# A change to a kernel

A Trainium2 kernel in raw Bass. Each change is traced through the code before it is run; then its result is given, and at the end why.

## The inputs

From the reference program:

~~~python
kernel_name = 'mk_flamingo_gated_d2_seqx_r4_c89df9'
~~~

The reference program's inputs, by name, type and shape:

~~~text
x: float32 [8, 112, 512]
ctx_512: float32 [8, 375, 128]
g_xattn: float32 [2]
g_ffn: float32 [2]
L0_xattn_Wq: float32 [2048, 512]
L0_xattn_w_kc_q: float32 [16, 128, 384]
L0_xattn_w_kc_kv: float32 [16, 128, 128]
L0_xattn_W_qr: float32 [16, 384, 64]
L0_xattn_W_kr: float32 [16, 128, 64]
L0_xattn_Wo: float32 [512, 2048]
L0_ffn_w1: float32 [2048, 512]
L0_ffn_b1: float32 [2048]
L0_ffn_w2: float32 [512, 2048]
L0_ffn_b2: float32 [512]
L1_xattn_Wq: float32 [2048, 512]
L1_xattn_w_kc_q: float32 [16, 128, 384]
L1_xattn_w_kc_kv: float32 [16, 128, 128]
L1_xattn_W_qr: float32 [16, 384, 64]
L1_xattn_W_kr: float32 [16, 128, 64]
L1_xattn_Wo: float32 [512, 2048]
L1_ffn_W0: float32 [2048, 512]
L1_ffn_bias0: float32 [2048]
L1_ffn_W1: float32 [512, 2048]
L1_ffn_bias1: float32 [512]
~~~

## The kernel

This version passes the check below. Parts that the changes do not touch are left out, as marked.

~~~python
from contextlib import ExitStack
import concourse.bass as bass
from concourse import mybir
ALU = mybir.AluOpType
ACT = mybir.ActivationFunctionType
AX_X = mybir.AxisListType.X
F32 = mybir.dt.float32
F16 = mybir.dt.float16
BF16 = mybir.dt.bfloat16
ds = bass.ds
P = 128
B, S, D = 8, 112, 512
L, DC = 375, 128
H, K, DCQ, R = 16, 128, 384, 64
F = 2048
T = B * S
NT = T // P
HALF = T // 2
LC, LP = 3, L // 3
LPAD = L + 1
DK = D // P
QK = DCQ // P
FK = F // P
PAIRS = H // 2
ABS_W = 512
N_ABS = 2 * D * F // (P * ABS_W)
WC = 4
W_SCALE = 64.0
M_SCALE = 1024.0
P_SCALE = 2.0 ** 14
KV_SCALE = 64.0
MAGIC = 1.5 * 2.0 ** 23
EPS = 1e-5
TURN, SCORES, EXPS, NORM = ("T",), ("X",), ("E",), ("N",)
def ropes(u, *blocks):
    return [("B", u, j) for j in blocks]
TENSOR = ([
    [TURN, SCORES, ("A", 2), ("S", 0), ("K", 2), *ropes(2, 0, 1)],
    [TURN, SCORES, ("A", 3), ("S", 1), ("K", 3), *ropes(2, 2)],
    [TURN, SCORES, *ropes(3, 0, 1), ("S", 2), ("K", 4), *ropes(3, 2)],
    [TURN, SCORES, ("S", 3), ("K", 5), ("C", 1), ("U", 0)],
    [TURN, SCORES, ("A", 0), ("G", 0), ("S", 4), ("K", 6), *ropes(0, 0, 1)],
    [TURN, SCORES, ("A", 1), ("S", 5), ("K", 7), ("R", 0), *ropes(0, 2)],
    [TURN, SCORES, *ropes(1, 0, 1), ("S", 6), ("K", 0), *ropes(1, 2)],
# ... lines 45 to 57 stand in the diff
    [TURN, EXPS, ("A", 3), ("S", 1), ("K", 3), ("V", 1)],
    [TURN, ("S", 2), EXPS, ("K", 4), ("H", 0)],
    [TURN, ("S", 3), EXPS, ("K", 5), ("H", 1), ("C", 1), ("U", 0)],
    [TURN, EXPS, ("A", 0), ("S", 4), ("K", 6), ("V", 2)],
    [TURN, EXPS, ("A", 1), ("S", 5), ("K", 7), ("R", 0), ("V", 3)],
    [TURN, ("S", 6), EXPS, ("K", 0)],
# ... lines 64 to 73 stand in the diff
])
VECTOR = ([
    [SCORES, TURN, NORM, ("A", 2), ("S", 0), *ropes(2, 0, 1)],
    [SCORES, TURN, NORM, ("A", 3), ("S", 1), *ropes(2, 2)],
    [SCORES, *ropes(3, 0, 1), TURN, ("S", 2), *ropes(3, 2), NORM],
    [SCORES, TURN, ("S", 3), NORM, ("L", 0), ("C", 1), ("U", 0)],
    [("L", 1), SCORES, TURN, NORM, ("A", 0), ("G", 0), ("S", 4), *ropes(0, 0, 1)],
    [SCORES, TURN, NORM, ("A", 1), ("S", 5), ("R", 0), *ropes(0, 2)],
    [SCORES, *ropes(1, 0, 1), TURN, ("S", 6), *ropes(1, 2), NORM],
# ... lines 83 to 92 stand in the diff
])
GPSIMD = ([
    [NORM, ("K", 2), *ropes(2, 1)],
    [NORM, ("K", 3), *ropes(2, 2)],
    [*ropes(3, 1, 2), NORM, ("K", 4)],
    [NORM, ("K", 5)],
    [NORM, ("K", 6), *ropes(0, 1)],
    [NORM, ("K", 7), *ropes(0, 2)],
    [*ropes(1, 1, 2), NORM, ("K", 0)],
    [NORM, ("K", 1)],
], [
    [NORM, ("K", 2)], [NORM, ("K", 3)], [NORM, ("K", 4)], [NORM, ("K", 5)],
    [NORM, ("K", 6)], [NORM, ("K", 7)], [NORM, ("K", 0)], [NORM, ("K", 1)],
])
MARKS = ("X", "T", "E", "N", "H", "L", "V")
SPLIT_KINDS = ("A", "C", "U", "M", "Q", "R")
def flamingo(nc, x_d, out_d, w, tab):
    with ExitStack() as ctx:
# ... lines 111 to 117 left out
        xnT = sb("xnT", [P, 2, DK, T], F16)
# ... lines 119 to 130 left out
        rinv = sb("rinv", [P, 2, 2], F32)
        SCRATCH = 17152
        arena = sb("arena", [P, 22528], F32)
        scratch = sb("scratch", [P, SCRATCH], F32)
# ... lines 135 to 209 left out
        def load_pair(sp, layer, q, free=None):
            order = ("qr", "kcq", "wq") if layer == 1 or free is not None else ("wq", "kcq", "qr")
# ... lines 212 to 253 left out
        def norm_apply(dve, m, t, x):
# ... lines 255 to 257 left out
            nc.vector.tensor_scalar(xn_sb[:, t % 2, :], x[:, t, :], n_mv[:, t, 0:1],
                                    n_rstd[:, t:t + 1], ALU.subtract,
                                    ALU.mult).then_inc(m.normed, 1)
# ... lines 261 to 268 left out
        def norm_high(act, m, t, bank):
            act.wait_ge(m.turned, t + 1)
            nc.scalar.activation(xnT[:, 0, :, t * P:(t + 1) * P],
                                 ps[:, bank, :].rearrange("p (c n) -> p c n", c=DK),
                                 ACT.Copy).then_inc(m.high, 1)
        def norm_low(dve, m, t, bank):
            dve.wait_ge(m.high, t + 1)
            nc.vector.tensor_tensor(xnT[:, 1, :, t * P:(t + 1) * P],
                                    ps[:, bank, :].rearrange("p (c n) -> p c n", c=DK),
                                    xnT[:, 0, :, t * P:(t + 1) * P],
                                    ALU.subtract).then_inc(m.low, 1)
# ... lines 280 to 309 left out
        def start_gpsimd(pool):
# ... lines 311 to 327 left out
            for b in range(0, B, 2):
                nc.gpsimd.tensor_tensor(kvn[0:LP, b:b + 2], kvn[0:LP, b:b + 2],
                                        kvt[0:LP, b:b + 2], ALU.add).then_inc(kv_roped, 1)
# ... lines 331 to 350 left out
        def kv_turn(pe, b):
# ... lines 352 to 355 left out
            for c in range(LC):
                last = nc.tensor.transpose(ps[:, 6 + b % 2, c * LP:(c + 1) * LP],
                                           kvn[0:LP, b, c, :], ident[0:LP, 0:LP])
            last.then_inc(kv_turned, 1)
        def kv_halves(act, b):
            act.wait_ge(kv_turned, b + 1)
            nc.scalar.activation(kvT[:, 0, b * L:(b + 1) * L], ps[:, 6 + b % 2, 0:L],
                                 ACT.Copy).then_inc(kv_high, 1)
        def kvn_high(act, b):
            act.wait_ge(kv_roped, b // 2 + 1)
            nc.scalar.activation(kvn_hi[0:LP, b:b + 2], kvn[0:LP, b:b + 2], ACT.Copy,
                                 scale=KV_SCALE).then_inc(kvn_halved, 1)
        def kvn_low(dve, b):
            dve.wait_ge(kvn_halved, b // 2 + 1)
            nc.vector.scalar_tensor_tensor(
                kvn_lo[0:LP, b:b + 2].rearrange("p b c d -> p (b c d)"),
                kvn[0:LP, b:b + 2].rearrange("p b c d -> p (b c d)"), KV_SCALE,
                kvn_hi[0:LP, b:b + 2].rearrange("p b c d -> p (b c d)"),
                ALU.mult, ALU.subtract).then_inc(kvn_split, 1)
        def kv_lows(dve, b):
            dve.wait_ge(kv_high, b + 1)
            nc.vector.tensor_tensor(kvT[:, 1, b * L:(b + 1) * L], ps[:, 6 + b % 2, 0:L],
                                    kvT[:, 0, b * L:(b + 1) * L],
                                    ALU.subtract).then_inc(kv_low, 1)
        asum = stat[:, 216:248]
        w_absed = sem("ternary_weights_abs")
# ... lines 382 to 391 stand in the diff
            split_order = [g for g in order if g[0] in SPLIT_KINDS]
            NS = len(split_order)
            split_at = {g: i for i, g in enumerate(split_order)}
            tag = f"l{layer}"
            raw = raw_sems[layer]
# ... lines 397 to 400 left out
            group_out = sem(f"{tag}_group_out")
# ... lines 402 to 414 left out
            turn_high = sem(f"{tag}_transposed_high")
            turn_out = sem(f"{tag}_transposed_out")
# ... lines 417 to 421 left out
            def nth_group(q, g):
                return nth(q, NG, at[g]) + (NG if g in this else 0)
# ... lines 424 to 432 left out
            def runs(p, g):
                if g[0] == "S":
                    return is_batch(batch(p, g[1], 3)[0])
                return is_batch(pair_of(p, g))
            def pair_of(p, g):
                return p if g in this or (g[0] == "K" and g[1] >= 2) else p + 1
            def bank(p, g):
                return ps[:, bank_of[g], :]
            def sums_ps(s):
                return bank(0, ("S", s))[:, 0:2 * S].rearrange("p (h n) -> p h n", h=2)
            def wait_bank(eng, p, g):
                here = [x for x in groups if bank_of[x] == bank_of[g]]
                i = here.index(g) - 1
                while True:
                    it = p if i >= 0 else p - 1
                    if isinstance(it, int) and it < -1:
                        return
                    if runs(it, here[i]):
                        break
                    i -= 1
                last = here[i]
                if last[0] == "S":
                    pair, s = batch(it, last[1], 3)
# ... lines 456 to 461 stand in the diff
                .rearrange("p (c n) -> p c n", c=LC)
            scores_ps = ps[:, 0:2, :]
            c_scale = 1.0 if layer == 0 else 1.0 / M_SCALE
            def pieces(p, g):
                kind, n = g[0], g[1]
                src = bank(p, g)
                if kind == "A":
                    return src[:, 0:HALF], qhk_hi[:, n % 2, :], qhk_lo[:, n % 2, :], 1.0 / W_SCALE
                if kind in ("C", "Q"):
# ... lines 471 to 473 left out
                if kind == "R":
                    return src[:, 0:2 * R], wkr_hi, wkr_lo, W_SCALE
                return src, mq_hi, mq_lo, M_SCALE
            with nc.Block() as block:
                @block.sync
                def _(sp):
                    if layer == 0:
                        start_sync(sp)
                    with sp.Fori(1, PAIRS) as q:
                        def free(n):
                            if n == "qr":
                                sp.wait_ge(group_done, nth_group(q - 1, ("R", 0)))
                            elif n in ("kckv", "wo"):
                                sp.wait_ge(group_done, nth_group(q - 1, last_u))
                            elif layer == 0:
                                sp.wait_ge(split_lo, nth(q - 1, 2, 0 if n == "wq" else 1))
                            else:
                                sp.wait_ge(group_done,
                                           nth_group(q - 1, ("M" if n == "wq" else "W", 0)))
                        load_pair(sp, layer, q, free)
                @block.tensor
                def _(pe):
                    def scores(p, s):
                        pe.wait_ge(group_out, nth_group(p, ("C" if layer == 0 else "Q",
# ... lines 498 to 502 left out
                        for i, (a, b) in enumerate(((qr_hi, kr_hi), (qr_hi, kr_lo), (qr_lo, kr_hi))):
                            for hh in range(2):
                                rows = slice(hh * R, (hh + 1) * R)
                                last = nc.tensor.matmul(scores_ps[:, hh, 0:L], a[rows, s, :],
# ... lines 507 to 509 left out
                    def keys(p, g):
                        q, b = pair_of(p, g), g[1]
                        wait_bank(pe, p, g)
                        pe.wait_ge(group_out, nth_group(q, ("R", 0)))
# ... lines 514 to 520 left out
                    def turn(p, s):
                        pe.wait_ge(prob_done, nth(p, B, s))
                        pe.wait_ge(turn_out, nth(p, B, s))
                        for c in range(LC):
                            for hh in range(2):
                                last = nc.tensor.transpose(
                                    turn_ps[0:LP, c, hh * S:(hh + 1) * S],
                                    prob[0:S, s % 2, hh, c * LP:(c + 1) * LP], ident[0:S, 0:S])
                        last.then_inc(turn_done, 1)
                    def weigh(it, slot):
                        p, s = batch(it, slot, 3)
                        pe.wait_ge(turn_out, nth(p, B, s) + 1)
                        if layer == 0 and isinstance(p, int) and p == 0:
                            pe.wait_ge(kvn_split, s // 2 + 1)
                        wait_bank(pe, it, ("S", slot))
                        for c in range(LC):
                            cols = slice(c * 2 * S, (c + 1) * 2 * S)
                            for i, (kv, pr) in enumerate(((kvn_hi, probT_hi), (kvn_hi, probT_lo),
                                                          (kvn_lo, probT_hi))):
                                last = nc.tensor.matmul(bank(it, ("S", slot))[:, 0:2 * S],
                                                        kv[0:LP, s, c, :],
                                                        pr[0:LP, s % 2, cols],
# ... lines 543 to 554 stand in the diff
                        kind, n = g[0], g[1]
                        if kind == "S":
                            weigh(p, n)
                            return
                        if kind == "K":
                            keys(p, g)
# ... lines 561 to 567 stand in the diff
                            pe.wait_ge(split_lo, nth(q, 2, 0))
                            cols = slice((n // 2) * HALF, (n // 2 + 1) * HALF)
                            last = three(out[:, 0:HALF],
# ... lines 571 to 583 stand in the diff
                            j = g[2]
                            last = three(out[:, 0:HALF],
                                         [lambda c, v=v: v[:, hh, j * P:(j + 1) * P]
                                          for v in (kcq_hi, kcq_lo)],
                                         [lambda c, v=v: v[:, n % 2, :]
                                          for v in (qhk_hi, qhk_lo)], 1)
                        if kind == "C":
                            pe.wait_ge(rope_add, nth(q, 8, 4 * n + 3))
                            pe.wait_ge(group_out, nth_group(q, ("G", 0)))
                            for c in range(QK):
                                for h in range(2):
                                    cols = slice(h * R, (h + 1) * R)
                                    last = nc.tensor.matmul(out[cols, 0:HALF], wqr[:, c, cols],
                                                            roped[:, h, c, :],
                                                            start=(c == 0), stop=(c == QK - 1))
                        if kind == "G":
# ... lines 600 to 603 left out
                        if kind == "R":
# ... lines 605 to 607 left out
                        if kind == "U":
                            pe.wait_ge(raw["kckv"], nth(q, 1, 0) * 16)
                            pe.wait_ge(raw["wo"], nth(q, 1, 0) * 16)
                            last = nc.tensor.matmul(out, raw_kckv[:, hh, :], raw_wo[:, hh, :],
                                                    start=True, stop=True)
                        if kind == "W":
                            pe.wait_ge(raw["kcq"], nth(q, 1, 0) * 16)
                            pe.wait_ge(group_out, nth_group(q, ("G", 0)))
                            for h in range(2):
                                cols = slice(h * R, (h + 1) * R)
                                for c in range(QK):
                                    at_k = (h * QK + c) * K
                                    last = nc.tensor.matmul(out[:, cols],
# ... lines 621 to 623 left out
                        if kind == "M":
                            pe.wait_ge(raw["wq"], nth(q, 1, 0) * 16)
                            pe.wait_ge(group_out, nth_group(q, ("W", 0)))
# ... lines 627 to 634 left out
                    def iteration(p, slots=range(B)):
                        for s in slots:
                            for g in TENSOR[layer][s]:
# ... lines 638 to 640 left out
                                elif g[0] == "T":
                                    if is_batch(batch(p, s, 2)[0]):
                                        turn(*batch(p, s, 2))
                                elif g[0] not in MARKS and runs(p, g):
# ... lines 645 to 654 left out
                    pe.wait_ge(group_out, NG)
# ... lines 656 to 663 left out
                def _(act):
                    def exps(p, s):
                        act.wait_ge(max_done, nth(p, B, s))
                        act.wait_ge(turn_done, nth(p, B, s))
                        for hh in range(2):
                            last = nc.scalar.activation(
                                prob[0:S, s % 2, hh, :], scores_ps[0:S, hh, 0:L], ACT.Exp,
                                bias=mxn[0:S, s % 2, hh:hh + 1],
                                accum_out=rsum[0:S, s % 2, hh:hh + 1])
                        last.then_inc(exp_done, 1)
                    def turned_out(p, s):
                        act.wait_ge(turn_done, nth(p, B, s) + 2)
# ... lines 676 to 683 stand in the diff
                                             sums_ps(slot), ACT.Copy,
                                             scale=1.0 / (P_SCALE * KV_SCALE)).then_inc(sum_high, 1)
                    def keys_out(p, g):
                        q, b = pair_of(p, g), g[1]
                        act.wait_ge(k_done, nth(q, B, b))
                        if not (first(p) or (isinstance(q, int) and q == 0 and b < 2)):
                            act.wait_ge(k_ready, nth(q, B, b - 2))
                        nc.scalar.activation(kr[:, b % 2, 0:L], bank(p, g)[:, 0:L], ACT.Copy,
                                             scale=1.0 / W_SCALE).then_inc(k_out, 1)
                    def group_hi(p, g):
# ... lines 694 to 699 left out
                        q = pair_of(p, g)
                        act.wait_ge(group_done, nth_group(q, g))
                        if g[0] == "U":
                            nc.scalar.activation(u_hi[:, ds(2 * q + g[1], 1), :],
                                                 bank(p, g)[:, None, :], ACT.Copy,
                                                 scale=W_SCALE).then_inc(group_high, 1)
                        else:
                            src, hi, _, scale = pieces(p, g)
                            nc.scalar.activation(hi, src, ACT.Copy, scale=scale)\
                                .then_inc(group_high, 1)
                    def weights_high(q, n):
                        name = ("wq", "kcq")[n]
                        act.wait_ge(raw[name], nth(q, 1, 0) * 16)
                        if not (isinstance(q, int) and q == 0):
                            act.wait_ge(group_done, nth_group(q - 1, (("A", 3), ("B", 3, 2))[n]))
# ... lines 715 to 719 left out
                        nc.scalar.activation(dst, src, ACT.Copy,
                                             scale=W_SCALE).then_inc(split_hi, 1)
                    def iteration(p, slots=range(B)):
                        for s in slots:
                            for g in SCALAR[layer][s]:
# ... lines 725 to 736 left out
                                elif g[0] not in MARKS and runs(p, g):
# ... lines 738 to 767 left out
                    iteration(PAIRS - 1)
                    iteration(PAIRS, range(3))
                @block.vector
                def _(dve):
                    def maxima(p, s):
# ... lines 773 to 779 stand in the diff
                    def sums_low(p, s, slot):
                        dve.wait_ge(sum_high, nth(p, B, s))
                        nc.vector.scalar_tensor_tensor(
                            ctx_lo[:, ds(2 * p, 2), s * S:(s + 1) * S], sums_ps(slot),
                            1.0 / (P_SCALE * KV_SCALE),
                            ctx_hi[:, ds(2 * p, 2), s * S:(s + 1) * S],
                            ALU.mult, ALU.subtract).then_inc(sum_out, 1)
                    def rope(p, q, g):
# ... lines 788 to 790 left out
                        for dst, t, rows, to in (
# ... lines 792 to 796 left out
                            last = nc.vector.tensor_tensor(
                                dst[to].rearrange("p (b n) -> p b n", b=B // 2), src[rows],
                                ropeq[rows, t:t + 1, :].to_broadcast([n_rows, B // 2, S]),
                                ALU.mult)
                        return last
                    def group_lo(p, g):
                        kind, n = g[0], g[1]
                        if kind == "S":
                            sums_low(*batch(p, n, 3), n)
                            return
                        if kind == "K":
                            return
                        q = pair_of(p, g)
                        if kind in SPLIT_KINDS:
                            dve.wait_ge(group_high, nth_split(q, g))
                            if kind == "U":
                                h = ds(2 * q + n, 1)
                                nc.vector.scalar_tensor_tensor(
                                    u_lo[:, h, :], bank(p, g)[:, None, :], W_SCALE, u_hi[:, h, :],
                                    ALU.mult, ALU.subtract).then_inc(group_out, 1)
                            else:
                                src, hi, lo, scale = pieces(p, g)
                                nc.vector.scalar_tensor_tensor(
                                    lo, src, scale, hi, ALU.mult,
                                    ALU.subtract).then_inc(group_out, 1)
                            return
                        dve.wait_ge(group_done, nth_group(q, g))
                        if kind == "G":
                            nc.vector.tensor_copy(wqr.rearrange("p c n -> p (c n)"),
                                                  bank(p, g)[:, 0:DCQ]).then_inc(group_out, 1)
                        if kind == "W":
                            nc.vector.tensor_copy(w_sb, bank(p, g)[:, 0:2 * R])\
                                .then_inc(group_out, 1)
                        if kind == "B":
                            if g[2] in (0, 2) and not (first(p) and n == 0):
                                dve.wait_ge(rope_add, nth(q, 8, 2 * (n - 1) + g[2] // 2))
# ... lines 833 to 843 stand in the diff
                                       (kcq_hi, kcq_lo, raw_kcq.rearrange(
                                           "p (h n) -> p h n", h=2)[:, :, 0:DCQ]))[n]
                        nc.vector.scalar_tensor_tensor(lo, src, W_SCALE, hi, ALU.mult,
                                                       ALU.subtract).then_inc(split_lo, 1)
                    def iteration(p, slots=range(B)):
                        for s in slots:
                            for g in VECTOR[layer][s]:
                                if g[0] == "X":
                                    if is_batch(p):
                                        maxima(p, s)
                                elif g[0] == "T":
                                    if is_batch(batch(p, s, 2)[0]):
                                        turned_low(*batch(p, s, 2))
                                    if layer == 0 and isinstance(p, int) and p == 0 and s < B // 2:
# ... lines 858 to 864 stand in the diff
                                elif g[0] not in MARKS and runs(p, g):
                                    group_lo(p, g)
                            if layer == 0 and first(p):
                                for b in kv_behind.get(s, ()):
                                    kv_lows(dve, b)
                    if layer == 0:
                        start_vector(dve)
                    dve.sem_inc(turn_out, 1)
                    dve.sem_inc(group_out, N_THIS)
# ... lines 874 to 880 left out
                def _(pool):
                    def add(q, u, second):
                        pool.wait_ge(group_out, nth_group(q, ("B", u, 2 if second else 1)))
# ... lines 884 to 886 left out
                    def keys_split(q, b):
# ... lines 888 to 892 left out
                        nc.gpsimd.tensor_tensor(kr_lo[:, b % 2, 0:L], kr[:, b % 2, 0:L],
                                                kr_hi[:, b % 2, 0:L],
                                                ALU.subtract).then_inc(k_ready, 1)
                    def normalise(p, s):
                        pool.wait_ge(recip_done, nth(p, B, s))
                        pool.sem_inc(taken, 1)
# ... lines 899 to 905 stand in the diff
                            for g in GPSIMD[layer][s]:
                                if g[0] == "N":
                                    if is_batch(p):
                                        normalise(p, s)
                                elif g[0] == "B" and runs(p, g):
                                    add(pair_of(p, g), g[1], g[2] == 2)
                                elif g[0] == "K" and runs(p, g):
                                    keys_split(pair_of(p, g), g[1])
# ... lines 914 to 963 left out
        def out_projection(layer, x_from):
# ... lines 965 to 978 left out
            with nc.Block() as block:
# ... lines 980 to 1030 left out
                def _(dve):
# ... lines 1032 to 1036 left out
                    def add(t):
# ... lines 1038 to 1040 left out
                        nc.vector.scalar_tensor_tensor(x_sb[:, t, :], ps[:, t % 2, :],
                                                       gscaled[:, layer:layer + 1], x_sb[:, t, :],
                                                       ALU.mult, ALU.add).then_inc(added, 1)
# ... lines 1044 to 1053 left out
                    def ternary(n):
# ... lines 1055 to 1061 left out
                        nc.vector.scalar_tensor_tensor(wtern[g][:, c, :], wraw[:, n % 2, :],
                                                       nthr[:, g:g + 1], junk[:, 0, :], ALU.is_lt,
                                                       ALU.subtract).then_inc(wused, 1)
                    def low_half(c):
                        dve.wait_ge(high, c + 1)
                        nc.vector.scalar_tensor_tensor(wsplit_lo[:, c, :], wraw[:, c % 2, :],
                                                       W_SCALE, wsplit_hi[:, c, :], ALU.mult,
                                                       ALU.subtract).then_inc(wused, 1)
# ... lines 1070 to 1096 left out
                def _(act):
                    if layer == 1:
                        for c in range(WC):
                            act.wait_ge(wload[c % 2], 16 * (c // 2 + 1))
                            nc.scalar.activation(wsplit_hi[:, c, :], wraw[:, c % 2, :], ACT.Copy,
                                                 scale=W_SCALE).then_inc(high, 1)
                        for t in range(NT):
                            norm_high(act, m, t, 4 + t % 2)
        def ffn0():
# ... lines 1106 to 1141 left out
            with nc.Block() as block:
                @block.sync
                def _(sp):
                    sp.dma_start(b1, w["b1"].to_broadcast([P, F])).then_inc(s_b1, 16)
# ... lines 1146 to 1175 left out
                def _(dve):
# ... lines 1177 to 1190 left out
                    def mean(t):
                        s = sc[:, t, :]
                        dve.wait_ge(gelu_done, t + 1)
                        nc.vector.tensor_scalar(s[:, NMEAN:NMEAN + 1], s[:, SUM:SUM + 1], -1.0 / F,
                                                None, ALU.mult).then_inc(h_mean, 1)
                    def scale(t):
                        s = sc[:, t, :]
                        dve.wait_ge(squared, t + 1)
                        nc.vector.tensor_scalar(s[:, VEPS:VEPS + 1], s[:, SQUARES:SQUARES + 1],
                                                1.0 / F, EPS, ALU.mult, ALU.add).then_inc(h_var, 1)
# ... lines 1201 to 1207 left out
                        nc.vector.scalar_tensor_tensor(s[:, QSCALE:QSCALE + 1],
                                                       s[:, RECIP:RECIP + 1], 127.0,
                                                       s[:, RSTD:RSTD + 1], ALU.mult,
                                                       ALU.mult).then_inc(hscale, 1)
                        nc.vector.tensor_scalar(s[:, FACTOR:FACTOR + 1], s[:, MAXN:MAXN + 1],
                                                nws[:, 1:2], gates[:, 2:3], ALU.mult, ALU.mult)
                    def rounded(t):
# ... lines 1215 to 1217 left out
                        nc.vector.tensor_scalar(hq[:, t % 2, :], h_sb[:, t % 3, :], MAGIC, 127.0,
                                                ALU.subtract, ALU.min).then_inc(hq_done, 1)
                    def finish(t):
                        dve.wait_ge(down_done, t + 1)
                        dve.wait_ge(xb_done, t + 1)
                        nc.vector.scalar_tensor_tensor(x_sb[:, t, :], ps[:, 7, :],
                                                       sc[:, t, FACTOR:FACTOR + 1], x_sb[:, t, :],
                                                       ALU.mult, ALU.add).then_inc(xout, 1)
# ... lines 1226 to 1304 left out
                def _(act):
                    act.preload_act_table(ACT.Gelu)
                    def xqT_out(t):
                        act.wait_ge(xqT_ps, t + 1)
                        nc.scalar.activation(xqT[:, t % 2].rearrange("p c n -> p (c n)"),
                                             psb[:, 4 * 1024:4 * 1024 + D],
                                             ACT.Copy).then_inc(xqT_sb, 1)
                    xqT_out(0)
                    xqT_out(1)
                    for k in range(NT + 5):
# ... lines 1315 to 1332 left out
                        if 0 <= k - 2 < NT:
# ... lines 1334 to 1337 left out
                            nc.scalar.activation(hqT[:, t % 2].rearrange("p c n -> p (c n)"),
                                                 psb[:, 5 * 1024:5 * 1024 + F],
                                                 ACT.Copy).then_inc(hqT_sb, 1)
                        if 0 <= k - 5 < NT:
                            norm_high(act, m, k - 5, 4)
        def ffn1():
# ... lines 1344 to 1358 left out
            with nc.Block() as block:
# ... lines 1360 to 1371 left out
                def _(pe):
# ... lines 1373 to 1382 left out
                    def down(t, bank):
                        pe.wait_ge(rounded, t + 1)
                        for c in range(FK):
                            cols = slice((c % 4) * 512, (c % 4 + 1) * 512)
# ... lines 1387 to 1403 left out
                def _(act):
# ... lines 1405 to 1407 left out
                    def gelu(j, f, bank):
                        act.wait_ge(up_done, j * FK + f + 1)
                        nc.scalar.activation(dT[:, ds(f, 1), j * HALF:(j + 1) * HALF],
                                             ps[:, bank:bank + 1, 0:HALF], ACT.Gelu,
                                             bias=bias0[:, ds(f, 1)],
                                             scale=1.0 / W_SCALE).then_inc(gelu_done, 1)
                    with act.Fori(0, FK // 8) as g:
                        for i in range(8):
                            gelu(0, 8 * g + i, i % 4)
                            if i % 4 == 0:
                                act.wait_ge(w_loaded[i // 4], 16 * g + 16)
                                nc.scalar.activation(w1_hi[:, ds(2 * g + i // 4, 1), :],
                                                     wraw[:, i // 4:i // 4 + 1, :], ACT.Copy,
                                                     scale=W_SCALE).then_inc(high, 1)
# ... lines 1422 to 1425 left out
                def _(dve):
                    dve.sem_inc(rounded, 2)
                    for c in range(WC):
                        dve.wait_ge(high, c + 1)
                        nc.vector.scalar_tensor_tensor(w1_lo[:, c, :], wraw[:, c % 2, :], W_SCALE,
                                                       w1_hi[:, c, :], ALU.mult,
                                                       ALU.subtract).then_inc(w_used, 1)
# ... lines 1433 to 1450 left out
def kernel(**inputs):
# ... lines 1452 to 1459 left out
    order = np.concatenate([q[0:128], q[192:320], q[128:192], q[320:384]])
# ... lines 1461 to 1503 left out
        return nc.dram_tensor(name, a.shape, mybir.dt.from_np(a.dtype), kind="ExternalInput").ap()
# ... lines 1505 to 1513 left out
~~~

## The check

Each version is built for the chip and then run in the instruction-level simulator with its race detector on. The run must end, and the outputs must be finite and agree with the reference within bounds. A version can fail by a data race, a semaphore race, a deadlock, NaN or inf, wrong values, a read of memory that it has not written, or a refusal by the build. The simulator fills memory that was never written with NaN and refuses most reads of bytes that still belong to an earlier tile.

## Change 1, to the kernel above

~~~diff
--- before.py
+++ after.py
@@ -45,13 +45,13 @@
     [TURN, SCORES, ("S", 7), ("K", 1), ("C", 0), ("U", 1)],
 ], [
     [TURN, SCORES, ("S", 0), ("K", 2), ("Q", 1)],
-    [TURN, SCORES, ("S", 1), ("K", 3), ("G", 0)],
+    [TURN, SCORES, ("S", 1), ("K", 3), ("G", 0), ("U", 0)],
     [TURN, SCORES, ("S", 2), ("K", 4), ("W", 0)],
     [TURN, SCORES, ("S", 3), ("K", 5), ("M", 0)],
-    [TURN, SCORES, ("S", 4), ("K", 6), ("U", 0)],
+    [TURN, SCORES, ("S", 4), ("K", 6), ("F", 0)],
     [TURN, SCORES, ("S", 5), ("K", 7), ("R", 0), ("Q", 0)],
     [TURN, SCORES, ("S", 6), ("K", 0), ("U", 1)],
-    [TURN, SCORES, ("S", 7), ("K", 1)],
+    [TURN, SCORES, ("S", 7), ("K", 1), ("F", 1)],
 ])
 SCALAR = ([
     [TURN, EXPS, ("A", 2), ("S", 0), ("K", 2), ("V", 0)],
@@ -64,10 +64,10 @@
     [TURN, ("S", 7), EXPS, ("K", 1), ("C", 0), ("U", 1)],
 ], [
     [TURN, ("S", 0), EXPS, ("K", 2), ("Q", 1)],
-    [TURN, ("S", 1), EXPS, ("K", 3)],
+    [TURN, ("S", 1), EXPS, ("K", 3), ("U", 0)],
     [TURN, ("S", 2), EXPS, ("K", 4)],
     [TURN, ("S", 3), EXPS, ("K", 5), ("M", 0)],
-    [TURN, ("S", 4), EXPS, ("K", 6), ("U", 0)],
+    [TURN, ("S", 4), EXPS, ("K", 6)],
     [TURN, ("S", 5), EXPS, ("K", 7), ("R", 0), ("Q", 0)],
     [TURN, ("S", 6), EXPS, ("K", 0), ("U", 1)],
     [TURN, ("S", 7), EXPS, ("K", 1)],
@@ -83,10 +83,10 @@
     [SCORES, TURN, ("S", 7), NORM, ("C", 0), ("U", 1)],
 ], [
     [SCORES, TURN, ("S", 0), NORM, ("Q", 1)],
-    [SCORES, TURN, ("S", 1), NORM, ("G", 0)],
+    [SCORES, TURN, ("S", 1), NORM, ("G", 0), ("U", 0)],
     [SCORES, TURN, ("S", 2), NORM, ("W", 0)],
     [SCORES, TURN, ("S", 3), NORM, ("M", 0)],
-    [SCORES, TURN, ("S", 4), NORM, ("U", 0)],
+    [SCORES, TURN, ("S", 4), NORM],
     [SCORES, TURN, ("S", 5), NORM, ("R", 0), ("Q", 0)],
     [SCORES, TURN, ("S", 6), NORM, ("U", 1)],
     [SCORES, TURN, ("S", 7), NORM],
@@ -382,10 +382,12 @@
         abs_loaded = [sem(f"ternary_part_loaded{i}") for i in range(2)]
         def attention(layer):
             groups = [g for slot in TENSOR[layer] for g in slot if g[0] not in MARKS]
-            order = [g for g in groups if g[0] not in ("S", "K")]
+            order = [g for g in groups if g[0] not in ("S", "K", "F")]
+            groups = [g for g in groups if g[0] != "Q"]
             NG = len(order)
             at = {g: i for i, g in enumerate(order)}
             bank_of = {g: 2 + i % 4 for i, g in enumerate(groups)}
+            bank_of.update({("Q", n): bank_of["F", n] for n in range(2) if layer == 1})
             N_THIS = at["C" if layer == 0 else "Q", 1] + 1
             this = order[:N_THIS]
             last_u = max((("U", 0), ("U", 1)), key=lambda g: (g in this, at[g]))
@@ -456,6 +458,8 @@
                     eng.wait_ge(sum_out, nth(pair, B, s))
                 elif last[0] == "K":
                     eng.wait_ge(k_out, nth(pair_of(it, last), B, last[1]))
+                elif last[0] == "F":
+                    eng.wait_ge(group_out, nth_group(pair_of(it, last), ("Q", last[1])))
                 else:
                     eng.wait_ge(group_out, nth_group(pair_of(it, last), last))
             turn_ps = ps[:, 6:8, :].rearrange("p a b -> p (a b)")[:, 0:LC * 288]\
@@ -543,12 +547,14 @@
                                                         start=(c == 0 and i == 0),
                                                         stop=(c == LC - 1 and i == 2))
                         last.then_inc(sum_done, 1)
-                    def three(out, lhs, rhs, chunks):
+                    def three(out, lhs, rhs, chunks, part=None):
                         n = 0
                         for c in range(chunks):
                             for i, j in ((0, 0), (0, 1), (1, 0)):
-                                last = nc.tensor.matmul(out, lhs[i](c), rhs[j](c), start=(n == 0),
-                                                        stop=(n == 3 * chunks - 1))
+                                if part is None or c in part:
+                                    last = nc.tensor.matmul(out, lhs[i](c), rhs[j](c),
+                                                            start=(n == 0),
+                                                            stop=(n == 3 * chunks - 1))
                                 n += 1
                         return last
                     def group(p, g):
@@ -561,7 +567,8 @@
                             return
                         q, hh = pair_of(p, g), n % 2
                         out = bank(p, g)
-                        wait_bank(pe, p, g)
+                        if kind != "Q":
+                            wait_bank(pe, p, g)
                         if layer == 0 and first(p) and g == ("A", 0):
                             pe.wait_ge(n0.low, (HALF + P - 1) // P)
                         if kind == "A":
@@ -571,13 +578,16 @@
                                          [lambda c, v=v: v[:, c, hh * K:(hh + 1) * K]
                                           for v in (wq_hi, wq_lo)],
                                          [lambda c, i=i: xnT[:, i, c, cols] for i in range(2)], DK)
-                        if kind == "Q":
+                        if kind in ("F", "Q"):
                             pe.wait_ge(group_out, nth_group(q, ("M", 0)))
                             cols = slice(n * HALF, (n + 1) * HALF)
                             last = three(out[:, 0:HALF],
                                          [lambda c, v=v: v[:, c * P:(c + 1) * P]
                                           for v in (mq_hi, mq_lo)],
-                                         [lambda c, i=i: xnT[:, i, c, cols] for i in range(2)], DK)
+                                         [lambda c, i=i: xnT[:, i, c, cols] for i in range(2)], DK,
+                                         (0, 1) if kind == "F" else (2, 3))
+                        if kind == "F":
+                            return
                         if kind == "B":
                             pe.wait_ge(group_out, nth_group(q, ("A", n)))
                             pe.wait_ge(split_lo, nth(q, 2, 1))
@@ -676,8 +686,7 @@
                         act.wait_ge(sum_done, nth(p, B, s))
                         nc.scalar.activation(
                             probT_hi[0:LP, s % 2, :].rearrange("p (c n) -> p c n", c=LC),
-                            turn_ps[0:LP, :, 0:2 * S], ACT.Copy,
-                            scale=P_SCALE).then_inc(turn_high, 1)
+                            turn_ps[0:LP, :, 0:2 * S], ACT.Copy).then_inc(turn_high, 1)
                     def sums_high(p, s, slot):
                         act.wait_ge(sum_done, nth(p, B, s) + 2)
                         nc.scalar.activation(ctx_hi[:, ds(2 * p, 2), s * S:(s + 1) * S],
@@ -773,7 +782,7 @@
                         dve.wait_ge(scores_done, nth(p, B, s))
                         nc.vector.tensor_reduce(mxn[0:S, s % 2, :], scores_ps[0:S, :, 0:L],
                                                 AX_X, ALU.max, negate=True).then_inc(max_done, 1)
-                    def reciprocal(p, s):
+                    def reciprocals(p, s):
                         dve.wait_ge(exp_done, nth(p, B, s) + 1)
                         nc.vector.reciprocal(rinv[0:S, s % 2, :],
                                              rsum[0:S, s % 2, :]).then_inc(recip_done, 1)
@@ -833,11 +842,11 @@
                             rope(p, q, g).then_inc(group_out, 1)
                     def turned_low(p, s):
                         dve.wait_ge(turn_high, nth(p, B, s))
-                        nc.vector.scalar_tensor_tensor(
+                        nc.vector.tensor_tensor(
                             probT_lo[0:LP, s % 2, :].rearrange("p (c n) -> p c n", c=LC),
-                            turn_ps[0:LP, :, 0:2 * S], P_SCALE,
+                            turn_ps[0:LP, :, 0:2 * S],
                             probT_hi[0:LP, s % 2, :].rearrange("p (c n) -> p c n", c=LC),
-                            ALU.mult, ALU.subtract).then_inc(turn_out, 1)
+                            ALU.subtract).then_inc(turn_out, 1)
                     def weights_low(q, n):
                         dve.wait_ge(split_hi, nth(q, 2, n))
                         hi, lo, src = ((wq_hi, wq_lo, raw_wq.rearrange("p (c n) -> p c n", c=DK)),
@@ -858,7 +867,7 @@
                                         kvn_low(dve, 2 * s)
                                 elif g[0] == "N":
                                     if is_batch(p):
-                                        reciprocal(p, s)
+                                        reciprocals(p, s)
                                 elif g[0] == "L":
                                     if is_batch(p + 1):
                                         weights_low(p + 1, g[1])
@@ -899,7 +908,7 @@
                         for hh in range(2):
                             last = nc.gpsimd.tensor_scalar(
                                 prob[0:S, s % 2, hh, :], prob[0:S, s % 2, hh, :],
-                                rinv[0:S, s % 2, hh:hh + 1], None, ALU.mult)
+                                rinv[0:S, s % 2, hh:hh + 1], P_SCALE, ALU.mult, ALU.mult)
                         last.then_inc(prob_done, 1)
                     def iteration(p, slots=range(B)):
                         for s in slots:
~~~

### Trace

**Step 1. Hunks in order.**
- TENSOR layer 1: `("U", 0)` moves from slot 4 to slot 1. New `("F", 0)` is in slot 4 and `("F", 1)` in slot 7.
- SCALAR and VECTOR layer 1: `("U", 0)` moves from slot 4 to slot 1.
- `attention`: F is left out of `order`, Q is left out of `groups`, and Q takes the bank of F with the same n (PSUM banks 2 to 5).
- `wait_bank`: an F occupant is waited for through `group_out` of Q.
- `three`: `part` selects chunks. `group`: Q skips `wait_bank`; F does chunks 0 and 1 and returns; Q does chunks 2 and 3.
- `turned_out` drops `scale=P_SCALE`; `turned_low` becomes a `tensor_tensor` subtract; `normalise` multiplies by `rinv` and then P_SCALE.
- `reciprocal` is renamed `reciprocals` at its definition and its printed call.

**Step 2. Banks.** The layer 1 `groups` list has 24 entries: S0 K2 S1 K3 G0 U0 S2 K4 W0 S3 K5 M0 S4 K6 F0 S5 K7 R0 S6 K0 U1 S7 K1 F1. With `2 + i % 4`:
- bank 2: S0 G0 W0 S4 K7 U1
- bank 3: K2 U0 S3 K6 R0 S7
- bank 4: S1 S2 K5 F0 S6 K1, plus Q0
- bank 5: K3 K4 M0 S5 K0 F1, plus Q1

Layer 0 has no F or Q, and its update generator is empty because of `if layer == 1`.

**Step 3. Counts.** `order` is Q1 G0 U0 W0 M0 R0 Q0 U1, so NG = 8. `at["Q", 1]` is 0, so N_THIS = 1 and `this` = [Q1]. PE issues the groups in exactly that order, and VECTOR increments `group_out` in that order: Q1, G0, U0, W0, M0, R0, Q0, U1. The split order is Q1 U0 M0 R0 Q0 U1, and SCALAR lists the same. F must not add to `group_done`. The line that increments it is left out, but `if kind == "F": return` leaves before every later branch, so F reaches no increment after that point.

**Step 4. Do F and Q work for the same pair?** F0 and Q0 are both outside `this`, so at iteration p both give p + 1. F1 is outside `this`, so at iteration p it works for p + 1; Q1 is in `this`, so at iteration p + 1 it also works for p + 1. At p = -1, F1 computes pair 0 and Q1 follows in iteration 0. At p = 7, `runs` sees pair 8 for F0, F1 and Q0, so none runs, and in iteration 8 Q1 is skipped too. The halves match on every trip.

**Step 5. Is the split accumulation intact?** In `three`, `n` advances for skipped chunks as well. F issues n = 0 to 5 with `start` true only at n = 0. Q issues n = 6 to 11 with `stop` at 11. Can anything clear the written bits of bank 4 or 5 in between? Between F0 and Q0 come S5 (bank 5), K7 (bank 2) and R0 (bank 3). Slot 5's turn uses banks 6 and 7, and scores use 0 and 1. Between F1 and Q1 come S0 (bank 2) and K2 (bank 3). The Trainium skill's PSUM page says a first matmul clears bits only in its own 2 KiB bank and quadrants, so the partial sum survives. No drain reads the bank until Q's completion, and matmuls complete in program order.

**Step 6. Who protects the bank around F and Q?**
- F0 waits for K5 by `k_out`; F1 waits for K0 by `k_out`. Q skips its wait, but F on the same queue has already taken the bank.
- Next on bank 4 is S6, which finds F0 and waits for Q0's `group_out`. PE has issued Q0 in slot 5, before S6.
- Next on bank 5 is K3. Its index gives i = -1, so `it` = p - 1 and the occupant is F1, hence `nth_group(p, ("Q", 1))`, which includes the extra NG. Q1 was issued in slot 0.
- At p = 7, S6 passes over the skipped F0 to K5, which did run.

The new occupant branch thus names the final reader of the bank.

**Step 7. Can the new waits form a cycle?** F0 in slot 4 waits for M0's `group_out`. VECTOR gives it in slot 3 after NORM(3), and SCALAR splits M0 after EXPS(3) and K5. Those need scores 3 and slot 3's K5, issued by PE before F0, and K3's `k_ready`, from GpSimd slot 1. S3 waits for U0's `group_out`, now in VECTOR slot 1. S5 waits for M0 (slot 3), R0 for K6's `k_out`, S7 for R0. K2 of the next iteration waits for S7's `sum_out` from VECTOR slot 7. K3 waits for Q1, the last item of VECTOR slot 0. Each wait points to work whose PE producer was issued earlier. The scores body is partly left out, but its group wait names Q of the same pair, and Q keeps its slots.

**Step 8. U0 earlier.** It takes bank 3 after K2 (`k_out`, slot 0), and waits `raw["kckv"]` and `raw["wo"]` at `nth(q, 1, 0) * 16`. Loads into those buffers wait for `last_u` of pair q - 1. `at["U", 1]` = 7 and `at["U", 0]` = 2, with neither in `this`, so `last_u` is still U1. For pair p + 1 that is U1 of pair p, issued in iteration p - 1 slot 6. The other refills wait for R0, W0 and M0, in slots 5, 2 and 3 of that same iteration. U0 in iteration p slot 1 therefore cannot block its own load, in whatever order the left-out lines issue the loads. `u_hi` and `u_lo` go to index `2 * q + n`, unchanged.

**Step 9. Is mq overwritten under F?** F1 (iteration p) and Q1 (iteration p + 1, slot 0) read mq for pair p + 1. The next write follows `group_done` of M0 in iteration p + 1 slot 3, issued after Q1. In-order completion finishes both readers first. F waits for the M0 of its own pair, so the first read comes after the write.

**Step 10. Scaling.** `normalise` now yields exp × rinv × 2^14, at most about 16384, which float16 holds. The transpose carries that value; `probT_hi` copies it, and `probT_lo` is the PSUM value minus `probT_hi`. `sums_high` and `sums_low` still divide by P_SCALE × KV_SCALE. The factor is applied exactly once, in both layers, since these functions are shared. Being a power of two, it changes no rounding of the normalised float values. The declaration of `prob` is left out; its transposes use the same `ident` as `kvn`. The only printed reader of the normalised `prob` is `turn`.

**Step 11. Operand legality.** The `tensor_tensor` has one PSUM input and one SBUF input, as the PSUM page permits (at most one from PSUM), and its output is in SBUF. The GpSimd `tensor_scalar` touches only SBUF; one scalar is a per-partition pointer and the other an immediate. The Trainium skill's page on scalar operands says an immediate is fp32 whatever the other scalar's dtype; nothing there forbids the mix. `turn_high` still orders VECTOR after SCALAR on the turn banks, and `prob_done` still follows the second multiply.

**Step 12. Rename.** Definition and call sit in the same Block function, and the call now names `reciprocals`. Another call in left-out lines cannot be seen.

**Step 13. Weighing.** No fault was found in counts, banks, waits or scaling. The riskiest new access is the F1 partial sum held in bank 5 across the loop edge; it is closed by `nth_group(pair_of(it, last), ("Q", last[1]))` holding K3 back, and by `start=(n == 0)` being false throughout Q. The remaining doubt lies in left-out lines. The forecast is that the version passes.

Verdict before the run: it passes the check (chance of passing: 90 in 100).

### Result

The version passed the check. It also gave the right result on a Trainium2 chip.

## Why change 1 passed

A near version produced NaN or inf:

~~~text
NonfiniteError: scratch has 82307 nonfinite elements, 97.98452380952381%
~~~

From that version to this one (the hunks that bear on the fault; 11 others are left out):

~~~diff
--- before.py
+++ after.py
@@ -677,6 +687,5 @@
                         nc.scalar.activation(
                             probT_hi[0:LP, s % 2, :].rearrange("p (c n) -> p c n", c=LC),
-                            turn_ps[0:LP, :, 0:2 * S], ACT.Copy,
-                            scale=P_SCALE).then_inc(turn_high, 1)
+                            turn_ps[0:LP, :, 0:2 * S], ACT.Copy).then_inc(turn_high, 1)
                     def sums_high(p, s, slot):
                         act.wait_ge(sum_done, nth(p, B, s) + 2)
@@ -834,9 +843,9 @@
                     def turned_low(p, s):
                         dve.wait_ge(turn_high, nth(p, B, s))
-                        nc.vector.scalar_tensor_tensor(
+                        nc.vector.tensor_tensor(
                             probT_lo[0:LP, s % 2, :].rearrange("p (c n) -> p c n", c=LC),
-                            turn_ps[0:LP, :, 0:2 * S], P_SCALE,
+                            turn_ps[0:LP, :, 0:2 * S],
                             probT_hi[0:LP, s % 2, :].rearrange("p (c n) -> p c n", c=LC),
-                            ALU.mult, ALU.subtract).then_inc(turn_out, 1)
+                            ALU.subtract).then_inc(turn_out, 1)
                     def weights_low(q, n):
                         dve.wait_ge(split_hi, nth(q, 2, n))
~~~

The easiest place to break was the move of the 2^14 factor. The kernel keeps it because three places change together: `normalise` gains `P_SCALE, ALU.mult, ALU.mult`, `turned_out` drops `scale=P_SCALE`, and `turned_low` drops its P_SCALE multiply. The sums are still divided once by `P_SCALE * KV_SCALE`.

The near version already had the multiply in `normalise`, which is not among the lines that differ, but kept both later ones. A probability p thus reached `probT_hi` as p × 2^28. The message fits that write: 82307 at 97.98452380952381% means 84000 elements, which is 125 partitions × 3 × 224, the `[0:LP]` slice with LC blocks of 2S columns. If that buffer is float16 (its declaration is left out), any p above about 2.4e-4 overflows. The failing instruction is likely the copy or the subtract behind it; the message names only `scratch`.

The rule, from the code: a factor divided out once may be applied once. At 2^14 the largest probability becomes about 16384 and stays finite.

The F and Q split is a separate risk, shown by no failing run. `start=(n == 0)` is false throughout Q, no other group uses the bank between F and Q, and the F branch in `wait_bank` holds the next user until Q is drained.

The trace in hindsight. The forecast was right. Step 10 decided it: "The factor is applied exactly once, in both layers." It counted the three places and the division, which is exactly what the near version gets wrong. Steps 2 to 6 closed the F and Q risk; the 24 entries, the bank lists, NG = 8 and n = 0 to 5 then 6 to 11 all recount correctly.

Step 13 ranked the F1 partial sum as the riskiest access, while the near version failed on scaling. Step 10's float16 claim rests on a left-out declaration; step 3 on a left-out `group_done` increment; step 12 on unseen calls. The check and the chip run settle those doubts for the inputs tried.

To carry over. When a scale factor moves to an earlier stage, list every place that applies or divides it, require it once in all, and compare the largest scaled value with the range of each buffer on the way.
